# A change to a kernel

A Trainium2 kernel in Tile for eight cores. Each change is traced through the code before it is run; then its result is given, and at the end why.

## The inputs

From the reference program:

~~~python
kernel_name = 'mk_flamingo_gated_d2_seqx_r8_aba2fa'
~~~

The reference program's inputs, by name, type and shape, before any split over the cores:

~~~text
x: bfloat16 [4, 256, 256]
ctx_1024: bfloat16 [4, 256, 128]
g_xattn: bfloat16 [2]
g_ffn: bfloat16 [2]
L0_xattn_Wq: bfloat16 [128, 128]
L0_xattn_bq: bfloat16 [128]
L0_xattn_Wk: bfloat16 [128, 128]
L0_xattn_bk: bfloat16 [128]
L0_ffn_gate_w: bfloat16 [1408, 256]
L0_ffn_down_w: bfloat16 [256, 704]
L0_ffn_gate_norm_w: bfloat16 [256]
L0_ffn_down_norm_w: bfloat16 [704]
L1_xattn_Wq: bfloat16 [256, 2048]
L1_xattn_Wk: bfloat16 [128, 2048]
L1_xattn_Wv: bfloat16 [128, 2048]
L1_xattn_Wo: bfloat16 [2048, 256]
L1_xattn_gq: bfloat16 [128]
L1_xattn_gk: bfloat16 [128]
L1_ffn_gate_w: bfloat16 [64, 256]
L1_ffn_gu_w: bfloat16 [64, 128, 256]
L1_ffn_dp_w: bfloat16 [64, 256, 64]
L1_ffn_sh_gate_w: bfloat16 [64, 256]
L1_ffn_sh_up_w: bfloat16 [64, 256]
L1_ffn_sh_down_w: bfloat16 [256, 64]
L1_ffn_sh_gate1_w: bfloat16 [1, 256]
~~~

## The kernel

This version passes the check below.

~~~python
import math
from concourse import mybir
import concourse.bass as bass
F32 = mybir.dt.float32
F16 = mybir.dt.float16
BF = mybir.dt.bfloat16
I32 = mybir.dt.int32
ACT = mybir.ActivationFunctionType
ALU = mybir.AluOpType
AX = mybir.AxisListType
OFF = 192.0
HOFF = 1536.0
EPS = 1e-5
LNEXP, SILU = "natural_log_exp_and_others", "silu_and_others"
def input_shard_spec():
    every = ("core_a", "core_b", "hbm")
    return {
        "x": (("core_a", "core_b"), "hbm", None),
        "ctx_1024": (("core_a", "core_b"), None, None),
        "L1_ffn_gu_w": (every, None, None),
        "L1_ffn_dp_w": (every, None, None),
    }
def kernel(tc, ins, outs):
    E = mybir.EngineType
    with tc.sbuf_pool(name="sb", bufs=1) as sb, tc.sbuf_pool(name="wk", bufs=1, reuse_waits="tile") as wk, \
            tc.psum_pool(name="psum", bufs=1) as pp, tc.tile_pool(name="dram", bufs=1, space=bass.MemoryType.DRAM) as dp:
        with tc.manual_schedule(engines={E.PE, E.Activation, E.DVE, E.Pool, E.SP}):
            body(tc, ins, outs, sb, wk, pp, dp)
def body(tc, ins, outs, sb, wk, pp, dp):
    nc = tc.nc
    V, S, G, T = nc.vector, nc.scalar, nc.gpsimd, nc.tensor
    def ps(name, dtype=F32, tag="c"):
        return pp.tile([128, 512 if dtype == F32 else 1024], dtype, name=name, tag=tag, bufs=1 if tag == "acc" else 3)
    def work(name, shape, tag, bufs, dtype=BF):
        return wk.tile(shape, dtype, name=name, tag=tag, bufs=bufs)
    def tile(name, shape, dtype=BF):
        return sb.tile(shape, dtype, name=name)
    def load(q, name, shape, src, dtype=BF):
        t = sb.tile(shape, dtype, name=name)
        q.dma_start(out=t[:], in_=src)
        return t
    def small(name, n=1, dtype=F32):
        return sb.tile([128, n], dtype, name=name)
    def const(name, val):
        t = sb.tile([128, 1], F32, name=name)
        V.memset(t[:], val)
        return t
    aux = pp.tile([128, 512], F32, name="aux", tag="aux", bufs=1)
    ident = tile("ident", [128, 128])
    V.memset(ident[:], 1.0)
    dummy = tile("dummy", [128, 128])
    V.memset(dummy[:], 0.0)
    G.affine_select(out=ident[:], in_=ident[:], compare_op=ALU.is_equal, fill=0.0, base=0,
                    pattern=[[-1, 128]], channel_multiplier=1)
    def warm(n, tag=None):
        o = ps("wm", F32, tag)[:, 384:512] if tag else aux[:, 384:512]
        for _ in range(n):
            T.matmul(o, dummy[:], dummy[:], start=True, stop=True)
    ctxn = load(nc.sync, "ctxn", [128, 2, 128], ins["ctx_1024"][:].rearrange("o (k p) c -> p (o k) c", p=128))
    wq0 = load(S, "wq0", [128, 128], ins["L0_xattn_Wq"][:])
    wk0 = load(nc.sync, "wk0", [128, 128], ins["L0_xattn_Wk"][:])
    gun = load(nc.sync, "gun", [128, 8, 256], ins["L1_ffn_gu_w"][:].rearrange("e p h -> p e h"))
    xt = load(S, "xt", [128, 256], ins["x"][:].rearrange("o t d -> (o t) d"))
    gw = load(nc.sync, "gw", [128, 11, 256], ins["L0_ffn_gate_w"][:].rearrange("(a p) h -> p a h", p=128))
    ga = tile("ga", [128, 2])
    gb = tile("gb", [128, 2])
    with nc.allow_non_contiguous_dma(reason="small vectors"):
        bq0 = load(G, "bq0", [128, 1], ins["L0_xattn_bq"][:].rearrange("(p o) -> p o", o=1))
        G.dma_start(out=ga[:], in_=ins["g_xattn"][:].partition_broadcast(128))
    dw = load(nc.sync, "dw", [128, 2, 704], ins["L0_ffn_down_w"][:].rearrange("(a p) i -> p a i", p=128))
    wk1 = load(nc.sync, "wk1", [128, 2048], ins["L1_xattn_Wk"][:])
    dpn = tile("dpn", [128, 2, 8, 64])
    for j in range(2):
        nc.sync.dma_start(out=dpn[:, j], in_=ins["L1_ffn_dp_w"][:].rearrange("e (p j) i -> p j e i", j=2)[:, j])
    with nc.allow_non_contiguous_dma(reason="small vectors"):
        G.dma_start(out=gb[:], in_=ins["g_ffn"][:].partition_broadcast(128))
        gn1 = load(G, "gn1", [128, 256], ins["L0_ffn_gate_norm_w"][:].partition_broadcast(128))
        gn2 = load(G, "gn2", [128, 704], ins["L0_ffn_down_norm_w"][:].partition_broadcast(128))
        gq = load(G, "gq", [128, 1], ins["L1_xattn_gq"][:].rearrange("(p o) -> p o", o=1))
        gk = load(G, "gk", [128, 1], ins["L1_xattn_gk"][:].rearrange("(p o) -> p o", o=1))
    wq1 = load(nc.sync, "wq1", [128, 2, 2048], ins["L1_xattn_Wq"][:].rearrange("(k p) f -> p k f", p=128))
    wv1 = load(nc.sync, "wv1", [128, 2048], ins["L1_xattn_Wv"][:])
    wo1 = load(nc.sync, "wo1", [128, 16, 256], ins["L1_xattn_Wo"][:].rearrange("(k p) f -> p k f", p=128))
    rtn = tile("rtn", [128, 256])
    nc.sync.dma_start(out=rtn[0:64, :], in_=ins["L1_ffn_gate_w"][:])
    nc.sync.dma_start(out=rtn[64:65, :], in_=ins["L1_ffn_sh_gate1_w"][:])
    shn = tile("shn", [128, 256])
    nc.sync.dma_start(out=shn[0:64, :], in_=ins["L1_ffn_sh_gate_w"][:])
    nc.sync.dma_start(out=shn[64:128, :], in_=ins["L1_ffn_sh_up_w"][:])
    sdn = load(nc.sync, "sdn", [128, 2, 64], ins["L1_ffn_sh_down_w"][:].rearrange("(p j) i -> p j i", j=2))
    ones = tile("ones", [128, 1])
    V.memset(ones[:], 1.0)
    moff = tile("moff", [128, 1])
    V.memset(moff[:], -OFF)
    twos = tile("twos", [128, 1])
    V.memset(twos[:], 2.0)
    mone = tile("mone", [128, 1])
    V.memset(mone[:], -1.0)
    onesf = tile("onesf", [128, 128], F32)
    V.memset(onesf[:], 1.0)
    c_zero = const("c_zero", 0.0)
    c_eps = const("c_eps", EPS)
    FK = (1.0 + EPS) ** -0.5
    c_eps2 = const("c_eps2", EPS * EPS / (1.0 + EPS))
    c_epsd = const("c_epsd", 128.0 * EPS)
    c_f1q = const("c_f1q", math.log(FK * 127e5))
    c_f2q = const("c_f2q", 0.5 * math.log(704.0) + math.log(127e5))
    c_off = const("c_off", -OFF)
    c_poff = const("c_poff", OFF)
    identf = tile("identf", [128, 128], F32)
    V.tensor_copy(identf[:], ident[:])
    identh = tile("identh", [128, 128], F16)
    V.tensor_copy(identh[:], ident[:])
    selk = tile("selk", [32, 16])
    V.tensor_tensor(selk[:], ident[0:32, 0:16], ident[0:32, 16:32], ALU.add)
    def transpose(out, in_, k=128):
        T.transpose(out, in_, {F32: identf, F16: identh, BF: ident}[in_.dtype][0:k, 0:k])
    act_set, act = S.preload_act_table_set, S.activation
    def rsqrt(name, src, bias, scale=1.0, n=1, outs=()):
        l = small(name + "_l", n)
        act(l[:], src, ACT.Ln, bias=bias[:], scale=scale)
        res = []
        for i, c in enumerate(outs or (c_zero,)):
            r = small(name + str(i), n)
            act(r[:], l[:], ACT.Exp, bias=c[:], scale=-0.5)
            res.append(r)
        return res if outs else res[0]
    def stats(name, src):
        st = small(name + "_st", 6)
        V.bn_stats(st[:], src)
        mv = small(name + "_mv", 2)
        V.bn_aggr(mv[:], st[:])
        return mv
    act_set(LNEXP)
    gwf = gw[:].rearrange("p a h -> p (a h)")
    dwf = dw[:].rearrange("p a i -> p (a i)")
    asum = small("asum", 4)
    gr = [work("gr", [128, 1408], "f28", 3) for _ in range(2)]
    grd = work("grd", [128, 1408], "f28", 3)
    def sum_w(col, w, start):
        for i in range(w.shape[1] // 128):
            T.matmul(aux[:, col:col + 1], w[:, i * 128:(i + 1) * 128], mone[:], start=(start and i == 0), stop=False)
    def sum_r(col, r, stop):
        for i in range(r.shape[1] // 128):
            T.matmul(aux[:, col:col + 1], r[:, i * 128:(i + 1) * 128], twos[:], start=False, stop=(stop and i == 10))
    def mean_mm(col, j):
        T.matmul(aux[:, col:col + 1], onesf[:], asum[:, j:j + 1], start=True, stop=True)
    def mean_of(name, col, numel):
        mean = small(name + "_m")
        V.tensor_scalar(mean[:], aux[:, col:col + 1], 1.0 / numel, 1e-5, ALU.mult, ALU.max)
        return mean
    def tanh_of(name, g):
        t = small(name, 2)
        act(t[:], g[:], ACT.Exp, bias=c_zero[:], scale=2.0)
        def add():
            V.tensor_scalar(t[:], t[:], 1.0, None, ALU.add)
        def inv():
            V.reciprocal(t[:], t[:])
        def last():
            V.tensor_scalar(t[:], t[:], -2.0, 1.0, ALU.mult, ALU.add)
        return t, (add, inv, last)
    kr = work("kr", [128, 16, 256], "kr8", 1)
    sqk = {}
    pks = {}
    def kpm(hp, tag="p"):
        pks[hp] = ps("pk", F32, tag)
        for i in range(2):
            hh = hp * 2 + i
            T.matmul(pks[hp][:, i * 256:(i + 1) * 256], wk1[:, hh * 128:(hh + 1) * 128], ctxT[:], start=True, stop=True)
    def kps(hp):
        S.copy(kr[:, hp * 2:hp * 2 + 2, :].rearrange("p a k -> p (a k)"), pks[hp][:])
        sqk[hp] = work("sqk", [128, 512], "k8", 8)
    def ksq(hp, sq=G):
        kf = kr[:, hp * 2:hp * 2 + 2, :].rearrange("p a k -> p (a k)")
        sq.tensor_tensor(sqk[hp][:], kf, kf, ALU.mult)
    def kq(hp):
        for i in range(2):
            for kt in range(2):
                col = 272 + kt * 16 + hp * 2 + i
                T.matmul(aux[:, col:col + 1], sqk[hp][:, i * 256 + kt * 128:i * 256 + (kt + 1) * 128], ones[:, 0:1],
                         start=True, stop=True)
    rkT = tile("rkT", [32, 256])
    rkb = tile("rkb", [128, 2, 2, 16])
    gg = small("gg")
    def rk_split(rk):
        rk3 = rk[:].rearrange("p (k h) -> p k h", k=2)
        V.tensor_copy(rkb[:, :, 0, :], rk3)
        V.tensor_tensor(rkb[:, :, 1, :], rk3, rkb[:, :, 0, :], ALU.subtract)
    def rk_tr():
        p = ps("rkp", BF, "acc")
        for kt in range(2):
            transpose(p[0:32, kt * 128:(kt + 1) * 128], rkb[:, kt, :, :].rearrange("p a h -> p (a h)"))
        V.tensor_copy(rkT[:], p[0:32, 0:256])
    pbt = {}
    def kn_alloc():
        return work("kT", [128, 16, 256], "big8", 1)
    def kn_pe(hp, tag="c"):
        pbt[hp] = ps("pb", F32, tag)
        for i in range(2):
            hh = hp * 2 + i
            T.matmul(pbt[hp][:, i * 256:(i + 1) * 256], selk[:, hh:hh + 1].to_broadcast([32, 128]), rkT[:], start=True, stop=True)
    def kn_v(hp, pool=False):
        dst = kT[:, hp * 2:hp * 2 + 2, :].rearrange("p a k -> p (a k)")
        src = kr[:, hp * 2:hp * 2 + 2, :].rearrange("p a k -> p (a k)")
        if pool:
            pbs = work("pbs", [128, 512], "f2k", 3, F32)
            S.activation(pbs[:], pbt[hp][:], ACT.Copy, scale=gg[:])
            G.tensor_tensor(dst, src, pbs[:], ALU.mult)
        else:
            V.scalar_tensor_tensor(dst, src, gg[:], pbt[hp][:], ALU.mult, ALU.mult)
    def kn(hp, pool=False, tag="c"):
        kn_pe(hp, tag)
        kn_v(hp, pool)
    stage = tile("stage", [128, 3072])
    wall = tile("wall", [128, 8, 3072])
    def st_gu_t(k, tag):
        p = ps("gup", BF, tag)
        for e in range(8):
            transpose(p[:, e * 128:(e + 1) * 128], gun[:, e, k * 128:(k + 1) * 128])
        def copy():
            dst = stage[:, k * 1024:(k + 1) * 1024].rearrange("p (q g e i) -> p q g e i", q=4, g=2, e=2)
            src = p[:].rearrange("p (q e g i) -> p q g e i", q=4, e=2, g=2)
            for g in range(2):
                S.copy(dst[:, :, g], src[:, :, g])
        return copy
    def st_dp_t(tag):
        p = ps("dpp", BF, tag)
        for q in range(4):
            for j in range(2):
                transpose(p[:, (q * 2 + j) * 128:(q * 2 + j + 1) * 128], dpn[:, j, 2 * q:2 * q + 2, :].rearrange("p e i -> p (e i)"))
        return lambda: S.copy(stage[:, 2048:3072], p[:])
    def send():
        with tc.collective(replica_groups=[list(range(8))], shared_outs=[wall[:]], sems=1) as cc:
            (recv,) = cc.sems
            inc = cc.remote_dma_broadcast_einops(wall[:], stage[:], remote_sem=recv, repeat="R p f -> S p R f")
            cc.wait_inc(recv, inc, acquire=[wall[:]])
    rtT = tile("rtT", [128, 2, 66])
    shT = tile("shT", [128, 2, 128])
    sdT = tile("sdT", [64, 256])
    def router_w():
        p = ps("rtp", BF, "p")
        for k in range(2):
            transpose(p[:, k * 66:k * 66 + 65], rtn[0:65, k * 128:(k + 1) * 128], 65)
            transpose(p[:, 256 + k * 128:256 + (k + 1) * 128], shn[:, k * 128:(k + 1) * 128])
        for j in range(2):
            transpose(p[0:64, 512 + j * 128:512 + (j + 1) * 128], sdn[:, j, :])
        V.tensor_copy(rtT[:, :, 0:65], p[:, 0:132].rearrange("p (k e) -> p k e", k=2)[:, :, 0:65])
        V.tensor_copy(shT[:].rearrange("p k e -> p (k e)"), p[:, 256:512])
        V.tensor_copy(sdT[:], p[0:64, 512:768])
    vv = {}
    def v_prep(kt, c, eng, tag="c"):
        if not vv:
            vv[0] = tile("vv", [128, 2, 2048])
        pv = ps("pv", F32, tag)
        T.matmul(pv[:], ctxT[:, kt * 128:(kt + 1) * 128], wv1[:, c * 512:(c + 1) * 512], start=True, stop=True)
        (S.copy if eng is S else V.tensor_copy)(vv[0][:, kt, c * 512:(c + 1) * 512], pv[:])
    warm(16)
    p = ps("ctp", BF)
    for k in range(2):
        transpose(p[:, k * 128:(k + 1) * 128], ctxn[:, k, :])
    warm(3)
    ctxT = tile("ctxT", [128, 256])
    V.tensor_copy(ctxT[:], p[:, 0:256])
    pa = ps("pa")
    T.matmul(pa[:, 0:128], wq0[:], wk0[:], start=True, stop=True)
    T.matmul(pa[:, 128:129], wk0[:], bq0[:], start=True, stop=True)
    warm(4)
    a_hi = tile("a_hi", [128, 128])
    a_lo = tile("a_lo", [128, 128])
    V.tensor_copy(a_hi[:], pa[:, 0:128])
    V.tensor_tensor(a_lo[:], pa[:, 0:128], a_hi[:], ALU.subtract)
    u0 = small("u0")
    V.tensor_copy(u0[:], pa[:, 128:129])
    pt = ps("pt")
    T.matmul(pt[:, 0:256], a_hi[:], ctxT[:], start=True, stop=False)
    warm(1)
    T.matmul(pt[:, 0:256], a_lo[:], ctxT[:], start=False, stop=True)
    warm(6)
    mv0 = stats("ln0", xt[:])
    r0 = rsqrt("ln0_r", mv0[:, 1:2], c_eps)
    t_hi = tile("t_hi", [128, 256])
    t_lo = tile("t_lo", [128, 256])
    V.tensor_scalar(t_hi[:], pt[:, 0:256], u0[:], None, ALU.add)
    V.scalar_tensor_tensor(t_lo[:], pt[:, 0:256], u0[:], t_hi[:], ALU.add, ALU.subtract)
    tha, tha_steps = tanh_of("tha", ga)
    for f in tha_steps:
        f()
    pe = []
    for m in range(2):
        e = ps("pe")
        pe.append(e)
        T.matmul(e[:, 0:256], t_hi[:, m * 128:(m + 1) * 128], ctxT[:], start=True, stop=False)
    for m in range(2):
        T.matmul(pe[m][:, 0:256], t_lo[:, m * 128:(m + 1) * 128], ctxT[:], start=False, stop=True)
    sgu = [st_gu_t(0, "acc"), st_gu_t(1, "c")]
    nmx = small("nmx", 2)
    z0 = small("z0", 2)
    rz0 = small("rz0", 2)
    p0 = work("p0", [128, 2, 256], "f2k", 3, F32)
    p0b = work("p0b", [128, 2, 256], "f2k", 3, F32)
    pT0 = work("pT0", [128, 2, 256], "f2k", 3, F32)
    for m in range(2):
        V.tensor_reduce(nmx[:, m:m + 1], pe[m][:, 0:256], AX.X, ALU.max, negate=True)
        act(p0[:, m, :], pe[m][:, 0:256], ACT.Exp, bias=nmx[:, m:m + 1], accum_out=z0[:, m:m + 1])
    xn0 = tile("xn0", [128, 256], F32)
    V.tensor_scalar(xn0[:], xt[:], mv0[:, 0:1], r0[:], ALU.subtract, ALU.mult)
    V.tensor_scalar(gr[0][:], gwf[:, 0:1408], 0.0, None, ALU.max)
    px0 = ps("px0", F32, "p")
    for k in range(2):
        transpose(px0[:, k * 128:(k + 1) * 128], xn0[:, k * 128:(k + 1) * 128])
    xnT = tile("xnT", [128, 2, 128], F32)
    sum_w(304, gwf, True)
    sgu[0]()
    pp0 = []
    for m in range(2):
        V.reciprocal(rz0[:, m:m + 1], z0[:, m:m + 1])
        V.tensor_scalar(p0b[:, m, :], p0[:, m, :], rz0[:, m:m + 1], tha[:, 0:1], ALU.mult, ALU.mult)
        t = ps("pp0", F32, "p")
        pp0.append(t)
    for m in range(2):
        for n in range(2):
            transpose(pp0[m][:, n * 128:(n + 1) * 128], p0b[:, m, n * 128:(n + 1) * 128])
        if m == 0:
            V.tensor_scalar(gr[1][:], gwf[:, 1408:2816], 0.0, None, ALU.max)
            V.tensor_copy(xnT[:].rearrange("p k t -> p (k t)"), px0[:, 0:256])
            sum_r(304, gr[0], False)
    sum_r(304, gr[1], True)
    V.tensor_copy(asum[:, 2:3], aux[:, 304:305])
    kpm(0)
    thb, thb_steps = tanh_of("thb", gb)
    sgu[1]()
    for m in range(2):
        V.tensor_copy(pT0[:, :, m * 128:(m + 1) * 128], pp0[m][:, 0:256].rearrange("p (n m) -> p n m", n=2))
    V.tensor_scalar(grd[:], dwf, 0.0, None, ALU.max)
    px = ps("px")
    def px_half(m):
        for k in range(2):
            T.matmul(px[:, m * 128:(m + 1) * 128], xnT[:, k, :], pT0[:, k, m * 128:(m + 1) * 128], start=(k == 0), stop=(k == 1))
    def unoff(eng, dst, src):
        if eng is S:
            S.activation(dst, src, ACT.Identity, bias=c_off[0:src.shape[0], :])
        else:
            V.tensor_scalar(dst, src, OFF, None, ALU.subtract)
    gq0 = work("gq0", [128, 2816], "big8", 1)
    dq0 = tile("dq0", [128, 1408])
    gwT = tile("gwT", [128, 2, 1408])
    dwT = tile("dwT", [128, 6, 256])
    def gw_tr(k, a0, a1, tag):
        p = ps("gtp", BF, tag)
        for a in range(a0, a1):
            transpose(p[:, (a - a0) * 128:(a - a0 + 1) * 128], gq0[:, a * 256 + k * 128:a * 256 + k * 128 + 128])
        return lambda: V.tensor_scalar(gwT[:, k, a0 * 128:a1 * 128], p[:, 0:(a1 - a0) * 128], OFF - 1.0, OFF + 1.0, ALU.max, ALU.min)
    NG = 1536
    kps(0)
    ksq(0)
    mean_mm(306, 2)
    kpm(1)
    kps(1)
    ksq(1)
    gmean = mean_of("tg", 306, 1408 * 256)
    px_half(0)
    px_half(1)
    thb_steps[0]()
    ginv = small("ginv")
    V.reciprocal(ginv[:], gmean[:])
    thb_steps[1]()
    V.tensor_scalar(gq0[:, 0:NG], gwf[:, 0:NG], ginv[:], OFF, ALU.mult, ALU.add)
    S.activation(gq0[:, NG:2816], gwf[:, NG:2816], ACT.Identity, bias=c_poff[:], scale=ginv[:])
    ev0 = gw_tr(0, 0, 6, "c")
    ev1 = gw_tr(1, 0, 6, "c")
    kpm(2)
    x1 = tile("x1", [128, 256], F32)
    V.tensor_tensor(x1[:], px[:, 0:256], xt[:], ALU.add)
    sum_w(305, dwf, True)
    sum_r(305, grd, True)
    ev2 = gw_tr(0, 6, 11, "c")
    ev3 = gw_tr(1, 6, 11, "p")
    mv1 = stats("ln1", x1[:])
    y1 = tile("y1", [128, 256], F32)
    V.scalar_tensor_tensor(y1[:], x1[:], mv1[:, 0:1], gn1[:], ALU.subtract, ALU.mult)
    V.tensor_copy(asum[:, 3:4], aux[:, 305:306])
    mean_mm(310, 3)
    kps(2)
    ksq(2)
    f1q, = rsqrt("f1", mv1[:, 1:2], c_eps2, outs=(c_f1q,))
    act_set(SILU)
    warm(8, "acc")
    def absmax(name, y):
        am = small(name + "_am")
        V.tensor_reduce(am[:], y, AX.X, ALU.max, apply_absolute_value=True)
        return am
    def quant(name, am, y, n, fq):
        ra = small(name + "_ra")
        V.reciprocal(ra[:], am[:])
        qs = small(name + "_qs")
        V.tensor_scalar(qs[:], ra[:], 127.0, fq[:], ALU.mult, ALU.min)
        q = tile(name + "_q", [128, n], F16)
        V.tensor_scalar(q[:], y, qs[:], HOFF, ALU.mult, ALU.add)
        return q
    am1 = absmax("q1", y1[:])
    dmean = mean_of("td", 310, 704 * 256)
    ev0()
    dinv = small("dinv")
    V.reciprocal(dinv[:], dmean[:])
    S.activation(dq0[:], dwf, ACT.Identity, bias=c_poff[:], scale=dinv[:])
    kpm(3)
    kps(3)
    ksq(3)
    q1 = quant("q1", am1, y1[:], 256, f1q)
    p = ps("q1p", F16, "acc")
    for k in range(2):
        transpose(p[:, k * 128:(k + 1) * 128], q1[:, k * 128:(k + 1) * 128])
    ev1()
    q1T = tile("q1T", [128, 2, 128])
    V.tensor_scalar(q1T[:].rearrange("p k t -> p (k t)"), p[:, 0:256], HOFF, None, ALU.subtract)
    for k in range(2):
        T.matmul(aux[:, 311:312], q1T[:, k, :], moff[:], start=(k == 0), stop=(k == 1))
    gm2 = small("gm2")
    c1a = small("c1a")
    V.tensor_scalar(c1a[:], am1[:], f1q[:], 127.0, ALU.mult, ALU.max)
    V.tensor_scalar(gm2[:], gmean[:], 1e-5 / 127.0 ** 2, None, ALU.mult)
    ev2()
    c1n = small("c1n")
    V.scalar_tensor_tensor(c1n[:], aux[:, 311:312], c1a[:], gm2[:], ALU.mult, ALU.mult)
    c1 = small("c1")
    V.tensor_tensor(c1[:], c1a[:], gm2[:], ALU.mult)
    nsq = small("nsq")
    V.tensor_copy(nsq[:], aux[:, 311:312])
    ev3()
    pgu = [(ps("pg"), ps("pu", F32, "p")) for c in range(2)]
    def gate_up(c, g):
        col = g * 704 + c * 352
        for k in range(2):
            T.matmul(pgu[c][g][:, 0:352], q1T[:, k, :], gwT[:, k, col:col + 352], start=(k == 0), stop=(k == 1))
    h = work("h", [128, 704], "f28", 3, F32)
    sg0 = work("sg0", [128, 704], "f28", 3, F32)
    gate_up(0, 0)
    gate_up(1, 0)
    for c in range(2):
        cs = slice(c * 352, (c + 1) * 352)
        act(sg0[:, cs], pgu[c][0][:, 0:352], ACT.Silu, bias=c1n[:], scale=c1[:])
    act_set(LNEXP)
    gate_up(0, 1)
    gate_up(1, 1)
    kpm(4)
    kpm(5)
    kpm(6, "c")
    e3 = small("e3")
    V.tensor_tensor(e3[:], c1[:], c1[:], ALU.mult)
    V.tensor_scalar(dq0[:], dq0[:], OFF - 1.0, OFF + 1.0, ALU.max, ALU.min)
    V.reciprocal(e3[:], e3[:])
    ssh = small("ssh", 2)
    hj = tile("hj", [128, 704])
    y2 = work("y2", [128, 704], "f28", 3, F32)
    c0, c1s = slice(0, 352), slice(352, 704)
    V.scalar_tensor_tensor(h[:, c0], pgu[0][1][:, 0:352], nsq[:], sg0[:, c0], ALU.add, ALU.mult)
    G.tensor_tensor(y2[:, c0], h[:, c0], gn2[:, c0], ALU.mult)
    V.scalar_tensor_tensor(h[:, c1s], pgu[1][1][:, 0:352], nsq[:], sg0[:, c1s], ALU.add, ALU.mult)
    for i, cs in enumerate((c0, c1s)):
        S.activation(hj[:, cs], h[:, cs], ACT.Square, bias=c_zero[:], accum_out=ssh[:, i:i + 1])
    V.tensor_scalar(e3[:], e3[:], 704.0 * EPS, None, ALU.mult)
    V.tensor_tensor(y2[:, c1s], h[:, c1s], gn2[:, c1s], ALU.mult)
    b2 = small("b2")
    V.tensor_tensor(b2[:], ssh[:, 0:1], e3[:], ALU.add)
    am2 = absmax("q2", y2[:])
    f2q, = rsqrt("f2", ssh[:, 1:2], b2, outs=(c_f2q,))
    dtps = []
    for j0, j1 in ((0, 4), (4, 6)):
        pw = ps("dtp", BF, "c")
        dtps.append(pw)
        for j in range(j0, j1):
            w = 128 if j < 5 else 64
            for a in range(2):
                transpose(pw[0:w, (j - j0) * 256 + a * 128:(j - j0) * 256 + a * 128 + 128],
                          dq0[:, a * 704 + j * 128:a * 704 + j * 128 + w])
    unoff(S, dwT[:, 0:4, :].rearrange("p j h -> p (j h)"), dtps[0][:])
    kps(4)
    ksq(4)
    kps(5)
    kps(6)
    kpm(7)
    kps(7)
    warm(16)
    q2 = quant("q2", am2, y2[:], 704, f2q)
    p = ps("q2p", F16, "acc")
    for j in range(6):
        w = 128 if j < 5 else 64
        transpose(p[0:w, j * 128:(j + 1) * 128], q2[:, j * 128:j * 128 + w])
    warm(6)
    d2 = small("d2")
    V.tensor_scalar(d2[:], am2[:], f2q[:], 127.0, ALU.mult, ALU.max)
    thb_steps[2]()
    unoff(V, dwT[:, 4, :], dtps[1][:, 0:256])
    unoff(V, dwT[0:64, 5, :], dtps[1][0:64, 256:512])
    dmt = small("dmt")
    V.tensor_scalar(dmt[:], dmean[:], thb[:, 0:1], 1e-5 / 127.0 ** 2, ALU.mult, ALU.mult)
    q2T = tile("q2T", [128, 6, 128])
    V.tensor_scalar(q2T[:, 0:5, :].rearrange("p j t -> p (j t)"), p[:, 0:640], HOFF, None, ALU.subtract)
    V.tensor_scalar(q2T[0:64, 5, :], p[0:64, 640:768], HOFF, None, ALU.subtract)
    d2t = small("d2t")
    V.tensor_scalar(d2t[:], d2[:], dmt[:], None, ALU.mult)
    V.scalar_tensor_tensor(gg[:], gq[:], 128.0 ** 0.5, gk[:], ALU.mult, ALU.mult)
    pd = ps("pd")
    for j in range(6):
        w = 128 if j < 5 else 64
        T.matmul(pd[:, 0:256], q2T[0:w, j, :], dwT[0:w, j, :], start=(j == 0), stop=(j == 5))
    ksq(5, V)
    ksq(6, V)
    ksq(7, V)
    for hp in range(8):
        kq(hp)
    sdp = st_dp_t("c")
    x2 = tile("x2", [128, 256], F32)
    V.scalar_tensor_tensor(x2[:], pd[:, 0:256], d2t[:], x1[:], ALU.mult, ALU.add)
    rk = rsqrt("rk", aux[:, 272:304], c_epsd, n=32)
    def ln_T(name, src, fill=(None, None, None)):
        mv = stats(name, src)
        r = rsqrt(name + "_r", mv[:, 1:2], c_eps)
        if fill[0]:
            fill[0]()
        xn = tile(name + "_n", [128, 256])
        V.tensor_scalar(xn[:], src, mv[:, 0:1], r[:], ALU.subtract, ALU.mult)
        p = ps(name + "_p", BF)
        for k in range(2):
            transpose(p[:, k * 128:(k + 1) * 128], xn[:, k * 128:(k + 1) * 128])
        if fill[1]:
            fill[1]()
        o = tile(name + "_T", [128, 2, 128])
        V.tensor_copy(o[:].rearrange("p k t -> p (k t)"), p[:, 0:256])
        return o
    def fill0():
        rk_split(rk)
    def fill1():
        rk_tr()
        kn_pe(0, "c")
    x2T = ln_T("ln2", x2[:], (fill0, fill1))
    kT = kn_alloc()
    kn_v(0)
    acc = pp.tile([128, 512], F32, name="acc", tag="acc", bufs=1)
    qb, rq, psc, nb, P, Pn, ptps, PTs, pos, obs, qsq = ({} for _ in range(11))
    mx = small("mx", 16)
    nb = small("nb", 16)
    z = small("z", 16)
    rz = small("rz", 16)
    def att_q(a, eng=S, sq=G):
        pq = ps("pq")
        for i in range(4):
            hh = a * 4 + i
            for k in range(2):
                T.matmul(pq[:, i * 128:(i + 1) * 128], wq1[:, k, hh * 128:(hh + 1) * 128], x2T[:, k, :],
                         start=(k == 0), stop=(k == 1))
        qb[a] = work("qb", [128, 512], "qb", 4)
        (S.copy if eng is S else V.tensor_copy)(qb[a][:], pq[:])
        qsq[a] = work("qsq", [128, 512], "a", 10)
        sq.tensor_tensor(qsq[a][:], qb[a][:], qb[a][:], ALU.mult)
    def att_r(a):
        for i in range(4):
            T.matmul(aux[:, 256 + a * 4 + i:257 + a * 4 + i], qsq[a][:, i * 128:(i + 1) * 128], ones[:, 0:1], start=True, stop=True)
        rq[a] = rsqrt("rq%d" % a, aux[:, 256 + a * 4:260 + a * 4], c_epsd, n=4)
    def att_s(g):
        psc[g] = ps("psc", F32, "p")
        for i in range(2):
            hh = g * 2 + i
            T.matmul(psc[g][:, i * 256:(i + 1) * 256], qb[hh // 4][:, (hh % 4) * 128:(hh % 4 + 1) * 128], kT[:, hh, :],
                     start=True, stop=True)
    def att_m(g):
        V.tensor_reduce(mx[:, g * 2:g * 2 + 2], psc[g][:].rearrange("p (a k) -> p a k", a=2), AX.X, ALU.max)
    def att_n(g):
        c = (g % 2) * 2
        V.scalar_tensor_tensor(nb[:, g * 2:g * 2 + 2], mx[:, g * 2:g * 2 + 2], -1.0, rq[g // 2][:, c:c + 2], ALU.mult, ALU.mult)
    def att_e(g):
        P[g] = work("P", [128, 2, 256], "a", 10)
        for i in range(2):
            hh = g * 2 + i
            act(P[g][:, i, :], psc[g][:, i * 256:(i + 1) * 256], ACT.Exp, bias=nb[:, hh:hh + 1],
                scale=rq[hh // 4][:, hh % 4:hh % 4 + 1], accum_out=z[:, hh:hh + 1])
    def att_z(g):
        Pn[g] = work("Pn", [128, 2, 256], "a", 10)
        V.reciprocal(rz[:, g * 2:g * 2 + 2], z[:, g * 2:g * 2 + 2])
        hh = g * 2
        V.tensor_scalar(Pn[g][:, 0, :], P[g][:, 0, :], rz[:, hh:hh + 1], None, ALU.mult)
        if g < 7:
            G.tensor_tensor(Pn[g][:, 1, :], P[g][:, 1, :], rz[:, hh + 1:hh + 2].to_broadcast([128, 256]), ALU.mult)
        else:
            V.tensor_scalar(Pn[g][:, 1, :], P[g][:, 1, :], rz[:, hh + 1:hh + 2], None, ALU.mult)
    def att_t(g):
        ptps[g] = ps("ptp", BF)
        for i in range(2):
            for kt in range(2):
                transpose(ptps[g][:, (i * 2 + kt) * 128:(i * 2 + kt + 1) * 128], Pn[g][:, i, kt * 128:(kt + 1) * 128])
    def att_c(g):
        PTs[g] = work("PT", [128, 4, 128], "a", 10)
        V.tensor_copy(PTs[g][:].rearrange("p k t -> p (k t)"), ptps[g][:, 0:512])
    def att_a(g):
        pos[g] = ps("po")
        for i in range(2):
            hh = g * 2 + i
            for kt in range(2):
                T.matmul(pos[g][:, i * 128:(i + 1) * 128], vv[0][:, kt, hh * 128:(hh + 1) * 128], PTs[g][:, i * 2 + kt, :],
                         start=(kt == 0), stop=(kt == 1))
    def att_b(g):
        obs[g] = work("ob", [128, 256], "ob", 4)
        S.copy(obs[g][:], pos[g][:, 0:256])
    def att_w(g):
        for i in range(2):
            hh = g * 2 + i
            T.matmul(acc[:, 0:256], obs[g][:, i * 128:(i + 1) * 128], wo1[:, hh, :], start=(hh == 0), stop=(hh == 15))
    att_q(0, S, V)
    att_s(0)
    att_r(0)
    att_m(0)
    kn(1)
    att_n(0)
    att_q(1, S, G)
    att_s(1)
    kn(2)
    att_e(0)
    sdp()
    send()
    att_s(2)
    kn(3)
    v_prep(0, 0, S)
    for g in range(11):
        if g == 3:
            att_r(2)
        if g == 5:
            att_r(3)
        if 1 <= g <= 8:
            att_t(g - 1)
        if g < 7:
            att_m(g + 1)
        if 1 <= g <= 8:
            att_c(g - 1)
        if 0 < g < 8:
            att_e(g)
        if g == 0:
            att_r(1)
        if g < 7:
            att_n(g + 1)
        if g < 8:
            att_z(g)
        if 2 <= g <= 9:
            att_a(g - 2)
            att_b(g - 2)
        if 1 <= g and g + 2 < 8:
            att_s(g + 2)
        if 3 <= g:
            att_w(g - 3)
        if g == 0:
            v_prep(1, 0, V)
        if g < 4:
            kn(g + 4, g > 0)
        if g == 1:
            att_q(2)
        if g == 3:
            att_q(3)
        if g in (1, 3, 5):
            v_prep(0, (g + 1) // 2, S)
        if g in (2, 4, 6):
            v_prep(1, g // 2, V)
        if g == 7:
            router_w()
        if g == 8 or g == 9:
            warm(4)
    x3 = tile("x3", [128, 256], F32)
    V.scalar_tensor_tensor(x3[:], acc[:, 0:256], tha[:, 1:2], x2[:], ALU.mult, ALU.add)
    warm(6)
    x3T = ln_T("ln3", x3[:], (lambda: warm(16), lambda: warm(3)))
    act_set(SILU)
    pl = ps("pl")
    for k in range(2):
        T.matmul(pl[:, 0:65], x3T[:, k, :], rtT[:, k, 0:65], start=(k == 0), stop=(k == 1))
    m1, m2, sgt, mgu = {}, {}, {}, {}
    def moe_gu(r):
        pg, pu = ps("mg", F32, "p"), ps("mu")
        for dst, g in ((pg, 0), (pu, 1)):
            for q in range(4):
                for k in range(2):
                    off = k * 1024 + q * 256 + g * 128
                    T.matmul(dst[:, q * 128:(q + 1) * 128], wall[:, r, off:off + 128], x3T[:, k, :],
                             start=(k == 0), stop=(k == 1))
        sgt[r] = work("sg", [128, 512], "a", 10)
        act(sgt[r][:], pg[:], ACT.Silu, bias=c_zero[:])
        mgu[r] = pu
    def moe_m1(r):
        m1[r] = work("m1", [128, 512], "k8", 8)
        V.tensor_tensor(m1[r][:], sgt[r][:], mgu[r][:], ALU.mult)
    def moe_m2(r):
        m2[r] = work("m2", [128, 512], "a", 10)
        V.tensor_tensor(m2[r][:], m1[r][:], wb[:, r * 512:(r + 1) * 512], ALU.mult)
    def moe_dp(r):
        for q in range(4):
            T.matmul(acc[:, 0:256], m2[r][:, q * 128:(q + 1) * 128], wall[:, r, 2048 + q * 256:2048 + (q + 1) * 256],
                     start=False, stop=(r == 7 and q == 3))
    psh = ps("shg")
    for g in range(2):
        for k in range(2):
            T.matmul(psh[0:64, g * 128:(g + 1) * 128], shT[:, k, g * 64:(g + 1) * 64], x3T[:, k, :],
                     start=(k == 0), stop=(k == 1))
    m8 = small("m8", 8)
    V.max(m8[:], pl[:, 0:64])
    nm = small("nm")
    V.tensor_scalar(nm[:], m8[:, 0:1], -0.5, None, ALU.mult)
    tt = small("tt", 65)
    act(tt[:, 64:65], pl[:, 64:65], ACT.Tanh, bias=c_zero[:], scale=0.5)
    act(tt[:, 0:64], pl[:, 0:64], ACT.Tanh, bias=nm[:], scale=0.5)
    sgs = tile("sgs", [64, 128])
    act(sgs[:], psh[0:64, 0:128], ACT.Silu, bias=c_zero[0:64, :])
    den = small("den", 64)
    V.tensor_scalar(den[:], tt[:, 0:64], -1.0, 1.0, ALU.mult, ALU.add)
    V.reciprocal(den[:], den[:])
    ex = small("ex", 64)
    V.scalar_tensor_tensor(ex[:], tt[:, 0:64], 1.0, den[:], ALU.add, ALU.mult)
    exm = small("exm", 64)
    zs = small("zs")
    V.scalar_tensor_tensor(exm[:], pl[:, 0:64], m8[:, 7:8], ex[:], ALU.is_ge, ALU.mult, accum_out=zs[:])
    ms = tile("ms", [64, 128], F32)
    V.tensor_tensor(ms[:], sgs[:], psh[0:64, 128:256], ALU.mult)
    V.reciprocal(zs[:], zs[:])
    wr = small("wr", 65, BF)
    V.tensor_scalar(wr[:, 0:64].rearrange("t (b a) -> t a b", b=2), exm[:].rearrange("t (a b) -> t a b", b=2), zs[:], None, ALU.mult)
    V.tensor_scalar(wr[:, 64:65], tt[:, 64:65], 0.5, 0.5, ALU.mult, ALU.add)
    moe_gu(0)
    moe_gu(1)
    moe_m1(0)
    p = ps("wrp", BF)
    transpose(p[0:65, 0:128], wr[:])
    moe_gu(2)
    wrT = tile("wrT", [65, 128])
    V.tensor_copy(wrT[:], p[0:65, 0:128])
    wd = dp.tile([2, 4096], BF, name="wd")
    nc.sync.dma_start(out=wd[:].rearrange("b (a t) -> (b a) t", t=128), in_=wrT[0:64, :])
    wb = work("wb", [128, 4096], "kr8", 1)
    for c in range(4):
        for b in range(2):
            (G if b else nc.sync).dma_start(out=wb[b * 64:(b + 1) * 64, c * 1024:(c + 1) * 1024],
                                            in_=wd[b, c * 1024:(c + 1) * 1024].partition_broadcast(64))
    moe_m1(1)
    pw = ps("shw")
    T.matmul(pw[0:64, 0:128], ident[0:65, 64:65].to_broadcast([65, 64]), wrT[:], start=True, stop=True)
    moe_gu(3)
    msw = tile("msw", [64, 128])
    V.tensor_tensor(msw[:], ms[:], pw[0:64, 0:128], ALU.mult)
    moe_m1(2)
    moe_gu(4)
    T.matmul(acc[:, 0:256], msw[:], sdT[:], start=True, stop=False)
    moe_m1(3)
    moe_gu(5)
    moe_m1(4)
    moe_gu(6)
    moe_m1(5)
    moe_gu(7)
    moe_m1(6)
    moe_m2(0)
    moe_dp(0)
    moe_m1(7)
    moe_m2(1)
    moe_dp(1)
    for r in range(2, 8):
        moe_m2(r)
        moe_dp(r)
    xo = tile("xo", [128, 256])
    V.scalar_tensor_tensor(xo[:].rearrange("t (p j) -> t p j", j=2), acc[:, 0:256].rearrange("t (j p) -> t p j", j=2),
                           thb[:, 1:2], x3[:].rearrange("t (p j) -> t p j", j=2), ALU.mult, ALU.add)
    every = tile("every", [128, 8, 256])
    with tc.collective(replica_groups=[list(range(8))], shared_outs=[every[:]], sems=2) as cc:
        incs = [cc.remote_dma_broadcast_einops(every[i * 64:(i + 1) * 64], xo[i * 64:(i + 1) * 64, :], remote_sem=cc.sems[i],
                                               repeat="R p f -> S p R f") for i in range(2)]
        for i in range(2):
            cc.wait_inc(cc.sems[i], incs[i], acquire=[every[i * 64:(i + 1) * 64]])
    for i in range(2):
        nc.sync.dma_start(out=outs[0][:].rearrange("b (h p) d -> p (b h) d", p=128)[i * 64:(i + 1) * 64], in_=every[i * 64:(i + 1) * 64])
~~~

## The check

Each version is built for the chip and then run in the instruction-level simulator with its race detector on. The run must end, and the outputs must be finite and agree with the reference within bounds. A version can fail by a data race, a semaphore race, a deadlock, NaN or inf, wrong values, a read of memory that it has not written, or a refusal by the build. The simulator fills memory that was never written with NaN and refuses most reads of bytes that still belong to an earlier tile. Tile gives a tile its slot at its first write; tiles of one tag take their slots in the order in which the code first writes them, while other ready work may be reordered; a deadlock over slots is found when the kernel is built.

## Change 1, to the kernel above

~~~diff
--- before.py
+++ after.py
@@ -304,7 +304,6 @@
         act(p0[:, m, :], pe[m][:, 0:256], ACT.Exp, bias=nmx[:, m:m + 1], accum_out=z0[:, m:m + 1])
     xn0 = tile("xn0", [128, 256], F32)
     V.tensor_scalar(xn0[:], xt[:], mv0[:, 0:1], r0[:], ALU.subtract, ALU.mult)
-    V.tensor_scalar(gr[0][:], gwf[:, 0:1408], 0.0, None, ALU.max)
     px0 = ps("px0", F32, "p")
     for k in range(2):
         transpose(px0[:, k * 128:(k + 1) * 128], xn0[:, k * 128:(k + 1) * 128])
@@ -320,22 +319,19 @@
     for m in range(2):
         for n in range(2):
             transpose(pp0[m][:, n * 128:(n + 1) * 128], p0b[:, m, n * 128:(n + 1) * 128])
-        if m == 0:
-            V.tensor_scalar(gr[1][:], gwf[:, 1408:2816], 0.0, None, ALU.max)
-            V.tensor_copy(xnT[:].rearrange("p k t -> p (k t)"), px0[:, 0:256])
-            sum_r(304, gr[0], False)
-    sum_r(304, gr[1], True)
-    V.tensor_copy(asum[:, 2:3], aux[:, 304:305])
-    kpm(0)
+    V.tensor_copy(xnT[:].rearrange("p k t -> p (k t)"), px0[:, 0:256])
+    G.tensor_scalar(grd[:], dwf, 0.0, None, ALU.max)
     thb, thb_steps = tanh_of("thb", gb)
     sgu[1]()
+    px = ps("px")
     for m in range(2):
         V.tensor_copy(pT0[:, :, m * 128:(m + 1) * 128], pp0[m][:, 0:256].rearrange("p (n m) -> p n m", n=2))
-    V.tensor_scalar(grd[:], dwf, 0.0, None, ALU.max)
-    px = ps("px")
-    def px_half(m):
         for k in range(2):
             T.matmul(px[:, m * 128:(m + 1) * 128], xnT[:, k, :], pT0[:, k, m * 128:(m + 1) * 128], start=(k == 0), stop=(k == 1))
+    for i in range(2):
+        V.tensor_scalar(gr[i][:], gwf[:, i * 1408:(i + 1) * 1408], 0.0, None, ALU.max)
+        sum_r(304, gr[i], i == 1)
+    V.tensor_copy(asum[:, 2:3], aux[:, 304:305])
     def unoff(eng, dst, src):
         if eng is S:
             S.activation(dst, src, ACT.Identity, bias=c_off[0:src.shape[0], :])
@@ -351,37 +347,34 @@
             transpose(p[:, (a - a0) * 128:(a - a0 + 1) * 128], gq0[:, a * 256 + k * 128:a * 256 + k * 128 + 128])
         return lambda: V.tensor_scalar(gwT[:, k, a0 * 128:a1 * 128], p[:, 0:(a1 - a0) * 128], OFF - 1.0, OFF + 1.0, ALU.max, ALU.min)
     NG = 1536
-    kps(0)
-    ksq(0)
     mean_mm(306, 2)
-    kpm(1)
-    kps(1)
-    ksq(1)
+    x1 = tile("x1", [128, 256], F32)
+    V.tensor_tensor(x1[:], px[:, 0:256], xt[:], ALU.add)
     gmean = mean_of("tg", 306, 1408 * 256)
-    px_half(0)
-    px_half(1)
-    thb_steps[0]()
+    st1 = small("st1", 6)
+    V.bn_stats(st1[:], x1[:])
     ginv = small("ginv")
     V.reciprocal(ginv[:], gmean[:])
-    thb_steps[1]()
+    mv1 = small("mv1", 2)
+    V.bn_aggr(mv1[:], st1[:])
+    kpm(0)
+    kps(0)
     V.tensor_scalar(gq0[:, 0:NG], gwf[:, 0:NG], ginv[:], OFF, ALU.mult, ALU.add)
     S.activation(gq0[:, NG:2816], gwf[:, NG:2816], ACT.Identity, bias=c_poff[:], scale=ginv[:])
+    kpm(1)
     ev0 = gw_tr(0, 0, 6, "c")
     ev1 = gw_tr(1, 0, 6, "c")
     kpm(2)
-    x1 = tile("x1", [128, 256], F32)
-    V.tensor_tensor(x1[:], px[:, 0:256], xt[:], ALU.add)
     sum_w(305, dwf, True)
     sum_r(305, grd, True)
+    ksq(0)
     ev2 = gw_tr(0, 6, 11, "c")
     ev3 = gw_tr(1, 6, 11, "p")
-    mv1 = stats("ln1", x1[:])
+    thb_steps[0]()
     y1 = tile("y1", [128, 256], F32)
     V.scalar_tensor_tensor(y1[:], x1[:], mv1[:, 0:1], gn1[:], ALU.subtract, ALU.mult)
-    V.tensor_copy(asum[:, 3:4], aux[:, 305:306])
-    mean_mm(310, 3)
-    kps(2)
-    ksq(2)
+    kps(1)
+    ksq(1)
     f1q, = rsqrt("f1", mv1[:, 1:2], c_eps2, outs=(c_f1q,))
     act_set(SILU)
     warm(8, "acc")
@@ -398,14 +391,16 @@
         V.tensor_scalar(q[:], y, qs[:], HOFF, ALU.mult, ALU.add)
         return q
     am1 = absmax("q1", y1[:])
+    thb_steps[1]()
+    V.tensor_copy(asum[:, 3:4], aux[:, 305:306])
+    mean_mm(310, 3)
+    ev0()
     dmean = mean_of("td", 310, 704 * 256)
-    ev0()
     dinv = small("dinv")
     V.reciprocal(dinv[:], dmean[:])
     S.activation(dq0[:], dwf, ACT.Identity, bias=c_poff[:], scale=dinv[:])
-    kpm(3)
-    kps(3)
-    ksq(3)
+    kps(2)
+    ksq(2)
     q1 = quant("q1", am1, y1[:], 256, f1q)
     p = ps("q1p", F16, "acc")
     for k in range(2):
@@ -442,6 +437,7 @@
     act_set(LNEXP)
     gate_up(0, 1)
     gate_up(1, 1)
+    kpm(3)
     kpm(4)
     kpm(5)
     kpm(6, "c")
@@ -474,9 +470,10 @@
                 transpose(pw[0:w, (j - j0) * 256 + a * 128:(j - j0) * 256 + a * 128 + 128],
                           dq0[:, a * 704 + j * 128:a * 704 + j * 128 + w])
     unoff(S, dwT[:, 0:4, :].rearrange("p j h -> p (j h)"), dtps[0][:])
-    kps(4)
+    for i in range(3, 6):
+        kps(i)
+    ksq(3)
     ksq(4)
-    kps(5)
     kps(6)
     kpm(7)
     kps(7)
~~~

### Trace

**Step 1. The hunks in order.**
- Hunk 1 removes the early V write of `gr[0]` (wk pool, tag "f28", 3 slots).
- Hunk 2 moves the `xnT` copy behind both `pp0` transposes. It puts the `grd` relu on G, inlines `px_half` into the `pT0` loop (PSUM tag "c"), and writes both `gr` tiles and their `sum_r(304, ...)` after it. `kpm(0)` leaves this place.
- Hunk 3 moves `x1` and its statistics ahead of `ginv`, with new tiles `st1` and `mv1`. It delays `kpm(0)`, `kps(0)`, `kpm(1)`, `ksq(0)`, `kps(1)`, `ksq(1)` and both `thb_steps`. The column-305 read and `mean_mm(310, 3)` go later.
- Hunk 4 puts these after `absmax`, with `ev0()` ahead of `dmean`; `kps(2)`/`ksq(2)` replace the third pair.
- Hunk 5 adds `kpm(3)` (tag "p") after `gate_up(1, 1)`.
- Hunk 6 runs `kps(3..5)`, then `ksq(3)` and `ksq(4)`.

**Step 2. Is the column-304 sum still whole in the shared `aux` bank?** A start=True matmul clears the written-bits of the whole bank, so any start in `aux` inside the group would lose the sum; the Trainium skill's PSUM page says this happens without an error. PE order is now `sum_w(304, gwf, True)` with 22 matmuls, start on i == 0; then `pp0` transposes (tag "p"), `px` matmuls (tag "c"), `sum_r(304, gr[0], False)` with 11, and `sum_r(304, gr[1], True)` with 11, stop at i == 10. No `warm` without a tag lies between, and `mean_mm(306, 2)` comes after. The group is intact, and `asum[:, 2:3]` is copied before `mean_mm` reads it.

**Step 3. Column 305, now read later.** `sum_w(305, dwf, True)` and `sum_r(305, grd, True)` are adjacent on PE. Next come `gw_tr` (tags "c", "p") and `warm(8, "acc")`, whose output is the "acc" bank. The first later `aux` write is `mean_mm(310, 3)`, which needs `asum[:, 3:4]`, so it follows the V copy. The later read loses nothing. `sum_w(305)` clearing bits while `gmean` reads 306 is excluded too: PE first runs `gw_tr(0, 0, 6)`, which needs `gq0`, hence `ginv`, hence `gmean`.

**Step 4. The `px` loop.** For m = 0, V writes `pT0[:, :, 0:128]`, then PE runs k = 0 with start and k = 1 with stop into columns 0:128. For m = 1 the same happens with 128:256. The second start clears bits only after the first group is finished, and data stay. `xnT` is written before, from `px0`, whose transposes are done. `p0b` and both `pp0` tiles are unchanged. `px` is first written when `pe[0]` is the oldest "c" tile, and its last reader, the Exp on S, stands earlier. All 256 columns are written before `x1` reads them, and no call of `px_half` remains.

**Step 5. "f28" slots.** The first writes are now `grd` (G), `gr[0]`, `gr[1]` (V): three fresh slots and no wait. Then `sg0` (S), `h` and `y2` take the three slots freed after `sum_r(304)` and `sum_r(305, grd)`. All those PE readers precede `gate_up(0, 0)`, on which `sg0` depends anyway. Sizes agree: 1408 bf16 and 704 fp32 are both 2816 bytes. No cycle appears here.

**Step 6. Is `G.tensor_scalar(grd[:], dwf, 0.0, None, ALU.max)` legal?** Both operands are SBUF bf16 over 128 partitions with one immediate; of the memories, the skill bars G from PSUM, which this call does not touch. Each Q7 core keeps to its own partitions. The reader is PE, a cross-engine dependency that Tile gives a semaphore. `dw` comes from a DMA traced earlier. The max with zero gives the same values as before.

**Step 7. Tag "p" slots, the main deadlock question.** First-write order is `px0`, `pp0`, `pp0`, pk0, pk1, pk2, gtp (`ev3`), pu0, pu1, pk3, pk4, pk5, pk7. With three slots:
- pk0 follows `px0`, freed by the `xnT` copy, earlier on V; pk1 and pk2 follow the `pp0` tiles, freed by the `pT0` copies.
- gtp follows pk0. `kps(0)` on S stands before the `gq0` activation, and pk0 needs only `ctxT` and `wk1`.
- pu0 follows pk1 (`kps(1)`) and pu1 follows pk2 (`kps(2)`); both are before the Silu on S.
- pk3 follows gtp, freed by `ev3()` on V before the gate matmuls.
- pk4 waits for pu0, read by the first `h` operation; pk5 waits for pu1, read by the second. Those need `sg0` and `nsq`, not any later PE work: the gate matmuls stand ahead of `kpm(3)` on PE.
- pk7 follows pk3. `kps(3)` stands on S after `unoff(S, ...)`, which needs `dtps[0]`; its transposes precede `kpm(7)` on PE.

Every wait points to work that the other queue reaches first, so the ring does not lock.

**Step 8. Tag "c" and "acc".** From `px` the "c" order is `px`, gtp0, gtp1, gtp2, pg0, pg1, pk6, dtp0, dtp1, `pd`. gtp1 follows the `gup` tile, freed by `sgu[1]()`. gtp2 follows `px`, freed by `x1`, which now comes sooner. pg0 and pg1 wait for `ev0` and `ev1`; pk6 waits for `ev2`; dtp0 and dtp1 wait for the Silu reads; `pd` waits for `unoff(S, ...)`, which reads dtp0. V's new order, `asum` copy, `ev0()`, `dmean`, waits only on PE work issued before the `q1p` transposes. The "acc" order is unchanged.

**Step 9. Moved definitions.** `x1` precedes `st1`; `bn_stats` fills six columns, `bn_aggr` gives `mv1`, and `y1` and `f1q` read it later. `thb_steps` still run add, reciprocal, last, after the Exp. `kr` and `sqk`: `kps(hp)` stands before `ksq(hp)` for 0 through 7, and all eight squares precede `kq`. The eight "sqk" tiles fit the eight "k8" slots. `kpm(3)` precedes `kps(3)`.

Tables: `f1` uses Ln and Exp before `act_set(SILU)`. The moved `kps` calls are copies; the skill lists copy among the functions present in every set. `st1` and `mv1` replace two tiles of equal size, so space does not grow.

**Step 10. Weighing.** No fault was found. The riskiest new access is `kpm(4)` and `kpm(5)` overwriting the `pu` banks right behind the gates. It is closed by the two `V.scalar_tensor_tensor(h[:, ...], pgu[...][1][:, 0:352], ...)` lines, which depend on no later PE instruction. The values are computed by the same arithmetic. The forecast is a pass; the residue of doubt is the builder's view of `tensor_scalar` on G.

Verdict before the run: it passes the check (chance of passing: 89 in 100).

### Result

The version passed the check.

## Why change 1 passed

A near version deadlocked:

~~~text
concourse.bass_interp.DeadlockException: Deadlock detected!
Tile pk_539 (needed by I-540, InstMatmult from kernel.py::169) is waiting for a slot of tag 'p' of pool 'psum' (bufs=3); all of that tag's slots are held by pk_421, pk_490, pk_536.
If the tiles on a line above must be live at the same time, raise bufs= for their tag or give some of them another tag.
Core 0, ins I-541, InstMatmult from kernel.py::169 deadlocked waiting for instruction I-540, InstMatmult from kernel.py::169 to start in instruction I-541
Core 0, ins I-543, InstMatmult from kernel.py::169 deadlocked waiting for instruction I-541, InstMatmult from kernel.py::169 to start in instruction I-543
[cut]
~~~

From that version to this one:

~~~diff
--- before.py
+++ after.py
@@ -374,4 +374,6 @@
     y1 = tile("y1", [128, 256], F32)
     V.scalar_tensor_tensor(y1[:], x1[:], mv1[:, 0:1], gn1[:], ALU.subtract, ALU.mult)
+    kps(1)
+    ksq(1)
     f1q, = rsqrt("f1", mv1[:, 1:2], c_eps2, outs=(c_f1q,))
     act_set(SILU)
@@ -398,7 +400,6 @@
     V.reciprocal(dinv[:], dmean[:])
     S.activation(dq0[:], dwf, ACT.Identity, bias=c_poff[:], scale=dinv[:])
-    kps(1)
-    ksq(1)
-    kpm(3)
+    kps(2)
+    ksq(2)
     q1 = quant("q1", am1, y1[:], 256, f1q)
     p = ps("q1p", F16, "acc")
@@ -437,4 +438,5 @@
     gate_up(0, 1)
     gate_up(1, 1)
+    kpm(3)
     kpm(4)
     kpm(5)
@@ -469,8 +471,8 @@
                           dq0[:, a * 704 + j * 128:a * 704 + j * 128 + w])
     unoff(S, dwT[:, 0:4, :].rearrange("p j h -> p (j h)"), dtps[0][:])
-    for i in range(2, 6):
+    for i in range(3, 6):
         kps(i)
-        if i < 5:
-            ksq(i, G if i < 4 else V)
+    ksq(3)
+    ksq(4)
     kps(6)
     kpm(7)
~~~

The weakest place is tag "p", three PSUM slots with PE and S each running in printed order. `kpm(5)` stands on PE before the `dtp` transposes. S reaches `kps(3)`, `kps(4)` and `kps(5)` only after `unoff(S, dwT[:, 0:4, :]...)`, which reads those transposes. So at most three "p" tiles may still be unread when `kpm(5)` starts writing, its own included.

Here `kps(1)` and `kps(2)` stand before the Silu. `ev3()` frees the third slot, so pk3, pk4 and pk5 are the only three. pk4 and pk5 get their slots when the two `h` lines read the `pu` tiles, and those lines need nothing later on PE.

The near version left `kps(2)` in `for i in range(2, 6)`, behind `unoff`. Its message lists `pk_421`, `pk_490`, `pk_536` as holders while `pk_539` waits; by the order of the code these are the tiles of `kpm(2)`, `kpm(3)`, `kpm(4)` and `kpm(5)`. PE waits for a `kps`, S for `unoff`, and `unoff` for transposes behind `kpm(5)`. Placing `kps(2)` before `quant` breaks that cycle. Moving `kpm(3)` alone would still leave pk2, pk3 and pk4 held (not run). The rule comes from the message and from the engine order in the code.

The trace in hindsight. Step 7 decided it: it followed the thirteen "p" tiles up to pk7, put `kps(1)` and `kps(2)` ahead of the Silu, and showed that pk4 and pk5 wait only on the `h` operations. Step 10 then named that same place as the riskiest.

The recount agrees: 22 and 11 matmuls for the column-304 sum, 2816 bytes in both "f28" shapes, and three slots each for "p", "c" and "f28".

One detail of step 1 is off: only `x1` and `bn_stats` stand ahead of `ginv`, while `V.bn_aggr(mv1[:], st1[:])` comes after the `ginv` reciprocal. Nothing rests on it.

Which freed "f28" slot `sg0` gets in step 5 is not printed, but every candidate's PE reader precedes `gate_up(0, 0)`. The result settles the open doubt about the builder accepting `G.tensor_scalar` on `dwf`; a chip run of it is not run.

To carry over. When PSUM fills and their evacuating copies are moved across in-order queues, count the tiles of the tag still unread at each new fill. Then check that the copy freeing a slot does not sit behind an instruction needing later work of the filling engine.
